# A change to a kernel

A Trainium2 kernel in raw Bass. Each change is traced through the code before it is run; then its result is given, and at the end why.

## The inputs

The reference program's inputs, by name, type and shape:

~~~text
x: float32 [4, 1024, 512]
ctx_768: float32 [4, 2048, 384]
mask_BxS_bf1: bool [4, 1024]
mask_BxS2_bf1: bool [4, 2048]
L0_attn_Wq: float32 [512, 512]
L0_attn_bq: float32 [512]
L0_attn_Wk: float32 [512, 512]
L0_attn_bk: float32 [512]
L0_attn_Wv: float32 [512, 512]
L0_attn_bv: float32 [512]
L0_attn_Wo: float32 [512, 512]
L0_attn_bo: float32 [512]
L0_xattn_Wq: float32 [512, 128]
L0_xattn_Wk: float32 [384, 128]
L0_xattn_Wv: float32 [384, 512]
L0_xattn_W_film_in: float32 [512, 1024]
L0_xattn_b_film_in: float32 [1024]
L0_xattn_W_film_out: float32 [512, 1024]
L0_xattn_b_film_out: float32 [1024]
L0_xattn_g_norm_in: float32 [512]
L0_xattn_b_norm_in: float32 [512]
L0_xattn_g_norm_out: float32 [512]
L0_xattn_b_norm_out: float32 [512]
L0_xattn_g_ffn: float32 [512]
L0_xattn_b_ffn: float32 [512]
L0_xattn_W1: float32 [512, 2048]
L0_xattn_b1: float32 [2048]
L0_xattn_W2: float32 [2048, 512]
L0_xattn_b2: float32 [512]
L0_xattn_log_dt: float32 [512]
L0_xattn_A_re: float32 [512, 64]
L0_xattn_A_im: float32 [512, 64]
L0_xattn_C_re: float32 [512, 64]
L0_xattn_C_im: float32 [512, 64]
L0_xattn_D_skip: float32 [512]
L0_xattn_mod_gate: float32 []
L0_ffn_W_exp: float32 [512, 2048]
L0_ffn_b_exp: float32 [2048]
L0_ffn_up_weights: float32 [11, 1024, 2, 2]
L0_ffn_up_bias: float32 [2048]
L0_ffn_down_weights: float32 [11, 1024, 2, 2]
L0_ffn_W_con: float32 [2048, 512]
L0_ffn_b_con: float32 [512]
L0_ffn_down_bias: float32 [512]
~~~

## The kernel

This version passes the check below. Parts that the changes do not touch are left out, as marked.

~~~python
import math
from contextlib import ExitStack
import numpy as np
import concourse.bass as bass
from concourse import mybir
F32 = mybir.dt.float32
F32R = mybir.dt.float32r
BF16 = mybir.dt.bfloat16
U8 = mybir.dt.uint8
ALU = mybir.AluOpType
ACT = mybir.ActivationFunctionType
AX = mybir.AxisListType
P = 128
B, S, D = 4, 1024, 512
DC = D // P
TILES = B * S // P
TPB = S // P
S2, DV = 2048, 384
VC = DV // P
GC = S2 // P
HEADS, DH = 4, 32
HID = 2048
HC = HID // P
TOPK = 32
NST = 64
EPS = 1e-5
SCALE = 1.0 / math.sqrt(32.0)
BIG = 1.0e30
TAKEN = -3.0e38
class Stage:
    def __init__(self, nc, ctx, name):
        self.nc, self.ctx, self.name, self.sems = nc, ctx, name, []
    def sb(self, name, shape, dt=F32):
        return self.ctx.enter_context(self.nc.sbuf_tensor(f"{self.name}_{name}", shape, dt))
    def psum(self, name, shape, dt=F32):
        return self.ctx.enter_context(self.nc.psum_tensor(f"{self.name}_{name}", shape, dt))
    def sem(self, name):
        self.sems.append(self.ctx.enter_context(self.nc.semaphore(f"{self.name}_{name}")))
        return self.sems[-1]
    def clear(self):
        with self.nc.Block() as block:
            @block.gpsimd
            def _(pool):
                for s in self.sems:
                    pool.sem_clear(s)
def rows(ap, start, n):
    return ap[bass.ds(start, n)]
def mm3(pe, out, w_hi, w_lo, m_hi, m_lo, start, stop):
    pe.matmul(out, w_hi, m_lo, start=start, stop=False)
    pe.matmul(out, w_lo, m_hi, start=False, stop=False)
    return pe.matmul(out, w_hi, m_hi, start=False, stop=stop)
def stage_taps(nc, A, tap_rows, taps_out):
    R = 32
    ROUND = 12582912.0
    LEVELS = 10
    TURN_1 = 6.28125
    TURN_2 = 0.0019350051879882812
    TURN_3 = 2.0 * math.pi - TURN_1 - TURN_2
    G = 16
    with ExitStack() as ctx:
        st = Stage(nc, ctx, "tp")
        sb, psum, sem = st.sb, st.psum, st.sem
        ident = sb("ident", [P, P])
        ldt = sb("ldt", [P, 1])
        dsk = sb("dsk", [P, DC])
        par = sb("par", [P, 4, NST])
        dt = sb("dt", [P, 3])
        dt_bits = sb("dt_bits", [P, 1], mybir.dt.int32)
        z = sb("z", [P, 6, LEVELS, NST])
        z_bits = sb("z_bits", [P, LEVELS, NST], mybir.dt.int32)
        lam = sb("lam", [P, LEVELS // 2, 2, NST])
        big = sb("big", [P, 5, 2, NST])
        w = sb("w", [P, 12, NST])
        ones = sb("ones", [P, NST])
        tab = [sb(f"tab{i}", [P, R, 2, NST]) for i in range(2)]
        tmp = [sb(f"tmp{i}", [P, 2, R // 2, NST]) for i in range(2)]
        tabT = [sb(f"tabT{i}", [P, R, P]) for i in range(2)]
        krow = sb("krow", [R, P, R])
        kd = sb("kd", [P, S])
        kT = sb("kT", [P, 2, P])
        ps_t = psum("ps_t", [P, 2, 4, P])
        ps_k = psum("ps_k", [R, 2, G, R])
        ps_o = psum("ps_o", [P, 2, 512])
        s_id = sem("identity")
        s_ld = sem("loaded")
        s_dsk = sem("skip_loaded")
        s_pow = sem("powers")
        s_tab = [sem(f"table{i}") for i in range(2)]
        s_tr = sem("transposed")
# ... lines 90 to 98 left out
        def grow(eng, table, t, power, n):
            for k in range(n.bit_length() - 1):
# ... lines 101 to 104 left out
                for part, (x, y, op) in enumerate(((pr, pi, ALU.subtract), (pi, pr, ALU.add))):
# ... lines 106 to 110 left out
        with nc.Block() as block:
# ... lines 112 to 190 left out
            def _(dve):
# ... lines 192 to 225 left out
                for c in range(DC):
# ... lines 227 to 254 left out
                    half = LEVELS // 2
                    if c >= 1:
                        dve.wait_ge(s_tab[1], c)
                    tt(lam[:, :, 0, :], X[:, 0:half], CO[:, 0:half], ALU.mult)
                    tt(lam[:, :, 1, :], X[:, 0:half], SI[:, 0:half], ALU.mult)
                    tt(big[:, :, 0, :], X[:, half:], CO[:, half:], ALU.mult)
                    dve.scalar_tensor_tensor(out=big[:, :, 1, :], in0=X[:, half:], scalar=-1.0, in1=SI[:, half:],
# ... lines 262 to 268 left out
                    tt(W[7], W[5], W[6], ALU.subtract)
# ... lines 270 to 284 left out
                    tt(W[5], W[5], W[6], ALU.subtract)
# ... lines 286 to 303 left out
        sb, psum, sem = st.sb, st.psum, st.sem
# ... lines 305 to 531 left out
def stage_attention(nc, A, x1_out, qt_out):
    SLOTS = 4
    with ExitStack() as ctx:
        st = Stage(nc, ctx, "at")
        sb, psum, sem = st.sb, st.psum, st.sem
# ... lines 537 to 633 left out
        with nc.Block() as block:
# ... lines 635 to 669 left out
            def _(pe):
# ... lines 671 to 728 left out
                def scores(b, j):
                    k, i = j % 2, b * TPB + j
                    pe.wait_ge(s_tc, i + 1)
                    pe.wait_ge(s_sc, i)
                    for c in range(DC):
                        last = pe.matmul(ps_s[:, 0:2 * P], tT[:, c, :], xT[:, k, c, :], start=(c == 0), stop=(c == DC - 1))
                    last.then_inc(s_s, 1)
# ... lines 736 to 741 left out
                def cross_q(i):
                    pe.wait_ge(s_x1Tc, i + 1)
                    pe.wait_ge(s_crow, min(i + 3, TILES) if isinstance(i, int) else i + 3)
# ... lines 745 to 748 left out
                def tile(b, j, first, last):
# ... lines 750 to 768 left out
                    if not last:
                        scores(*after(b, j, 1))
                        if not (isinstance(b, int) and i + 2 >= TILES):
# ... lines 772 to 779 left out
                scores(0, 0)
                x_turned(0, 1)
                batches(pe, tile)
                x1_turned(TILES - 1, 1)
                cross_q(TILES - 1)
            @block.scalar
            def _(act):
# ... lines 787 to 807 left out
                def scores_copied(i, k):
                    act.wait_ge(s_s, i + 1)
                    act.wait_ge(s_crow, i + 1)
                    act.activation(sc[:, k, :], ps_s[:, 0:2 * P], ACT.Identity, bias=crow[:, k, :], scale=SCALE).then_inc(s_sc, 1)
                def exponentials(i, k):
                    act.wait_ge(s_mx, i + 1)
                    act.wait_ge(s_att, i)
                    act.activation(p1[:, :], sc[:, k, 64:64 + P], ACT.Exp, bias=mx[:, k, 0:1], accum_out=den[:, k, 0:1])
                    act.activation(p2[0:64, :], sc[0:64, k, 0:P], ACT.Exp, bias=mx[0:64, k, 1:2], accum_out=den[0:64, k, 1:2])
                    act.activation(p2[64:128, :], sc[64:128, k, P:2 * P], ACT.Exp, bias=mx[64:128, k, 1:2],
                                   accum_out=den[64:128, k, 1:2]).then_inc(s_p, 1)
# ... lines 819 to 831 left out
                def tile(b, j, first, last):
# ... lines 833 to 843 left out
                    if not last:
                        scores_copied(i + 1, 1 - k)
                        if not (isinstance(b, int) and i + 2 >= TILES):
                            x_copied(i + 2, k)
                        exponentials(i + 1, 1 - k)
# ... lines 849 to 853 left out
                exponentials(0, 0)
                batches(act, tile)
                x1_copied(TILES - 1)
                q_hi(TILES - 1, 1, TILES // 2 - 1)
                store(TILES - 1, 1)
                for k in range(2):
                    act.wait_ge(s_st[k], 16 * TILES // 2)
                    act.wait_ge(s_sq[k], 32 * TILES // 2)
            @block.vector
            def _(dve):
# ... lines 864 to 880 left out
                def queries_copied(i, k):
                    dve.wait_ge(s_t, i + 1)
                    dve.wait_ge(s_s, i)
                    dve.tensor_scalar(crow[:, k, :], ps_c[:, 0:1], bqk[:, 0:1], SCALE, ALU.add, ALU.mult).then_inc(s_crow, 1)
# ... lines 885 to 910 left out
                def q_lo(i, k):
                    dve.wait_ge(s_qh, i + 1)
                    dve.tensor_tensor(qhl[:, k, 1, :], ps_c[:, P:2 * P], qhl[:, k, 0, :].bitcast(F32), ALU.subtract)\
                       .then_inc(s_ql, 1)
                def tile(b, j, first, last):
# ... lines 916 to 934 left out
                    dve.tensor_scalar(x1[:, k, :], res[:, :], mv[:, 0:1], rstd[:, 0:1], ALU.subtract, ALU.mult)\
# ... lines 936 to 939 left out
                q_lo(TILES - 1, 1)
        st.clear()
def stage_keys(nc, A, kt_out, km_out):
    GROUPS = B * S2 // 512
    with ExitStack() as ctx:
        st = Stage(nc, ctx, "ky")
        sb, psum, sem = st.sb, st.psum, st.sem
# ... lines 947 to 968 left out
        with nc.Block() as block:
# ... lines 970 to 1005 left out
                    if not first:
                        pe.wait_ge(s_lo, g - 1)
                    for c in range(VC):
                        last = pe.matmul(ps_k[:, k, :], wk[:, c, :], cT[:, k, c, :], start=(c == 0), stop=(c == VC - 1))
                    last.then_inc(s_k, 1)
                turn(0, 0, 1)
                turn(1, 1, 1)
                project(0, 0, first=True)
                with pe.Fori(1, GROUPS // 2) as j:
                    turn(2 * j, 0, j + 1)
                    project(2 * j - 1, 1)
                    turn(2 * j + 1, 1, j + 1)
                    project(2 * j, 0)
                project(GROUPS - 1, 1)
            @block.scalar
            def _(act):
                def copies(g, k):
                    if not (isinstance(g, int) and g < 2):
                        act.wait_ge(s_k, g - 1)
                    for c in range(VC):
                        act.wait_ge(s_t, VC * g + c + 1)
                        act.activation(cT[:, k, c, :], ps_t[:, c, :], ACT.Copy).then_inc(s_tc, 1)
                def hi(g, k, stores):
                    act.wait_ge(s_k, g + 1)
                    act.wait_ge(s_st[k], 16 * stores)
                    act.activation(khl[:, k, 0, :], ps_k[:, k, :], ACT.Copy).then_inc(s_hi, 1)
                def store(g, k):
                    act.wait_ge(s_lo, g + 1)
                    act.dma_start(kt_out[:, :, bass.ds(g * 512, 512)].rearrange("h p g -> p h g"),
                                  khl[:, k, :, :].bitcast(F32)).then_inc(s_st[k], 16)
                copies(0, 0)
                copies(1, 1)
                hi(0, 0, 0)
                with act.Fori(1, GROUPS // 2) as j:
                    copies(2 * j, 0)
                    store(2 * j - 2, 0)
                    hi(2 * j - 1, 1, j - 1)
                    copies(2 * j + 1, 1)
                    store(2 * j - 1, 1)
                    hi(2 * j, 0, j)
                store(GROUPS - 2, 0)
                hi(GROUPS - 1, 1, GROUPS // 2 - 1)
                store(GROUPS - 1, 1)
                for k in range(2):
                    act.wait_ge(s_st[k], 16 * GROUPS // 2)
            @block.vector
            def _(dve):
                dve.wait_ge(s_ms, 16)
                dve.tensor_scalar(mask[:, :], mask_u8[:, :], BIG, -BIG, ALU.mult, ALU.add).then_inc(s_mask, 1)
                with dve.Fori(0, GROUPS // 2) as j:
                    for k in range(2):
                        dve.wait_ge(s_hi, 2 * j + k + 1)
                        dve.tensor_tensor(khl[:, k, 1, :], ps_k[:, k, :], khl[:, k, 0, :].bitcast(F32), ALU.subtract).then_inc(s_lo, 1)
        st.clear()
def stage_cross(nc, A, qt_in, kt_in, km_in, ac_out):
    SEGS = 32
    SEG = S2 // SEGS
    KEEP = 3
# ... lines 1064 to 1069 stand in the diff
        sb, psum, sem = st.sb, st.psum, st.sem
        ident = sb("ident", [P, P])
        raw = sb("raw", [P, 2, 2, DV])
        ctx_hl = sb("ctx_hl", [P, 2, GC, DV], F32R)
        ks = sb("ks", [P, HEADS, S2], F32R)
        qs = sb("qs", [P, 2, HEADS, P], F32R)
        ones = sb("ones", [P, 1])
        s_buf = sb("s_buf", [P, 2, HEADS, S2])
        prob = sb("prob", [P, 2, S2])
        cand = sb("cand", [P, HEADS, 2 * BACK])
        cand_b = sb("cand_b", [P, HEADS, NW])
        top = sb("top", [P, 2, HEADS, TOPK])
# ... lines 1082 to 1087 stand in the diff
        rec = sb("rec", [P, HEADS])
        diag = sb("diag", [P, HEADS, P])
        a32 = sb("a32", [P, 2, 4, P])
        aT = sb("aT", [P, 2, GC, P], F32R)
        ac = sb("ac", [P, 2, DV])
        ps_s = psum("ps_s", [P, 4, 512])
        ps_t = psum("ps_t", [P, 2, 4, P])
        ps_ac = psum("ps_ac", [P, DV])
        ps_f = psum("ps_f", [1, HEADS])
        s_const = sem("constants")
        s_raw = [sem(f"raw_loaded{k}") for k in range(2)]
        s_chi = sem("ctx_hi")
        s_clo = sem("ctx_lo")
        s_ks = [sem(f"k_stacked{h}") for h in range(HEADS)]
        s_qs = [sem(f"q_stacked{k}") for k in range(2)]
        s_s = sem("scores_done")
        s_sc = sem("scores_copied")
        s_cand = sem("row_flags_done")
        s_f = sem("flags_summed")
        s_chk = sem("tops_final")
        s_den = sem("denominator")
# ... lines 1109 to 1114 stand in the diff
        s_a32 = sem("attn_copied")
        s_ac = sem("mix_done")
        s_acc_c = sem("mix_copied")
        s_st = [sem(f"mix_stored{k}") for k in range(2)]
        with nc.Block() as block:
            @block.sync
            def _(sp):
                def keys(b, h):
                    if b >= 1:
                        sp.wait_ge(s_s, HEADS * (TPB * b - 1) + h + 1)
                    for q in range(3):
                        sp.dma_start(ks[32 * q:32 * q + 32, h, :].bitcast(F32),
                                     kt_in[q % 2][h * DH:(h + 1) * DH, b * S2:(b + 1) * S2]).then_inc(s_ks[h], 16)
                    sp.dma_start(ks[96:97, h, :].bitcast(F32), km_in[b:b + 1, :]).then_inc(s_ks[h], 16)
                def queries(t):
                    if t >= 2:
                        sp.wait_ge(s_s, HEADS * (t - 1))
                    for q in range(3):
                        sp.dma_start(qs[32 * q:32 * q + 32, t % 2, :, :].bitcast(F32),
                                     qt_in[q // 2].rearrange("(h e) t -> e h t", e=DH)[:, :, t * P:(t + 1) * P]
                                     ).then_inc(s_qs[t % 2], 16)
                def context(b, g):
                    i = 8 * b + g
                    if i >= 2:
                        sp.wait_ge(s_clo, i - 1)
                    sp.dma_start(raw[:, g % 2, :, :],
                                 A["ctx_768"][b][g * 256:(g + 1) * 256, :].rearrange("(n p) v -> p n v", p=P)
                                 ).then_inc(s_raw[g % 2], 16)
                def store(t):
                    sp.wait_ge(s_acc_c, t + 1)
                    sp.dma_start(rows(ac_out, t * P, P), ac[:, t % 2, :]).then_inc(s_st[t % 2], 16)
                sp.wait_ge(s_const, 3)
                queries(0)
                for h in range(HEADS):
                    keys(0, h)
                queries(1)
                context(0, 0)
                context(0, 1)
                for t in range(TILES):
                    b = t // TPB
                    if t + 2 < TILES:
                        queries(t + 2)
                    if t % TPB == TPB - 2 and b + 1 < B:
                        for h in range(HEADS):
                            keys(b + 1, h)
                        context(b + 1, 0)
                        context(b + 1, 1)
                    if t % TPB == 0:
                        for g in range(2, 8):
                            context(b, g)
                    if t >= 1:
                        store(t - 1)
                store(TILES - 1)
                for k in range(2):
                    sp.wait_ge(s_st[k], 16 * TILES // 2)
            @block.gpsimd
            def _(pool):
                pool.memset(ks[96:128, :, :].bitcast(F32), 0.0)
                pool.memset(qs[96:128, :, :, :].bitcast(F32), 1.0)
                pool.drain().then_inc(s_const, 1)
                pool.memset(ident[:, :], 0.0)
                pool.drain()
                pool.affine_select(out=ident[:, :], in_=ident[:, :], compare_op=ALU.not_equal, fill=1.0,
                                   base=0, pattern=[[-1, P]], channel_multiplier=1).then_inc(s_const, 1)
                pool.memset(ones[:, :], 1.0).then_inc(s_const, 1)
                def lo(t, g):
                    pool.wait_ge(s_a32, 4 * t + g + 1)
                    pool.tensor_tensor(aT[:, 1, 4 * g:4 * g + 4, :], a32[:, g % 2, :, :],
                                       aT[:, 0, 4 * g:4 * g + 4, :].bitcast(F32), ALU.subtract).then_inc(s_aTl, 1)
                def context_lo(b, g):
# ... lines 1185 to 1194 stand in the diff
                    lo(t, 0)
                    lo(t, 1)
                    if t % TPB == 0:
                        for g in range(4, 8):
                            context_lo(t // TPB, g)
                lo(TILES - 1, 2)
                lo(TILES - 1, 3)
            @block.tensor
            def _(pe):
                pe.wait_ge(s_const, 3)
                def scores(t, h):
                    n = HEADS * t + h
                    if h == 0:
                        pe.wait_ge(s_qs[t % 2], 48 * (t // 2 + 1))
                    if t % TPB == 0:
                        pe.wait_ge(s_ks[h], 64 * (t // TPB + 1))
                    if n >= 1:
                        pe.wait_ge(s_sc, n)
                    for c in range(4):
                        last = pe.matmul(ps_s[:, c, :], qs[:, t % 2, h, :], ks[:, h, c * 512:(c + 1) * 512], start=True, stop=True)
                    last.then_inc(s_s, 1)
                def sum_flags(t):
                    pe.wait_ge(s_cand, t + 1)
                    if t >= 1:
# ... lines 1219 to 1226 stand in the diff
                            pe.wait_ge(s_a32, 4 * t + 2 * half)
                    for c in range(8):
                        k0 = half * HALF + c * P
                        last = pe.matmul(ps_t[:, c // 4, c % 4, :], s_buf[:, t % 2, h, k0:k0 + P], diag[:, h, :],
                                         start=(h == 0 and c % 4 == 0), stop=(h == HEADS - 1), skip_group_check=True)
                    last.then_inc(s_dg, 1)
                def mix(t):
                    pe.wait_ge(s_aTl, 4 * t + 4)
                    if t % TPB == 0:
                        pe.wait_ge(s_clo, 8 * (t // TPB + 1))
                    if t >= 1:
                        pe.wait_ge(s_acc_c, t)
                    for c in range(GC):
                        last = mm3(pe, ps_ac[:, :], aT[:, 0, c, :], aT[:, 1, c, :],
                                   ctx_hl[:, 0, c, :], ctx_hl[:, 1, c, :], start=(c == 0), stop=(c == GC - 1))
                    last.then_inc(s_ac, 1)
                for h in range(HEADS):
                    scores(0, h)
                scores(1, 0)
                for t in range(TILES):
                    sum_flags(t)
# ... lines 1248 to 1259 stand in the diff
                        scores(t + 2, 0)
                    for h in range(HEADS):
                        turn(t, 1, h)
                mix(TILES - 1)
            @block.scalar
            def _(act):
                def copy(t, h):
                    n = HEADS * t + h
                    act.wait_ge(s_s, n + 1)
                    if t >= 2:
                        act.wait_ge(s_dg, 8 * (t - 2) + 4 + h + 1)
                    act.activation(s_buf[:, t % 2, h, :], ps_s[:, :, :].rearrange("p c n -> p (c n)"), ACT.Copy).then_inc(s_sc, 1)
                def denominators(t):
                    act.wait_ge(s_chk, t + 1)
# ... lines 1274 to 1284 stand in the diff
                        act.wait_ge(s_ac, t)
                    act.activation(aT[:, 0, 4 * g:4 * g + 4, :], ps_t[:, g % 2, :, :], ACT.Copy).then_inc(s_aTh, 1)
                    if 4 * t + g >= 2:
                        act.wait_ge(s_aTl, 4 * t + g - 1)
                    act.activation(a32[:, g % 2, :, :], ps_t[:, g % 2, :, :], ACT.Copy).then_inc(s_a32, 1)
                def mixed(t):
                    act.wait_ge(s_ac, t + 1)
                    if t >= 2:
                        act.wait_ge(s_st[t % 2], 16 * (t // 2))
                    act.activation(ac[:, t % 2, :], ps_ac[:, :], ACT.Copy, scale=1.0 / HEADS).then_inc(s_acc_c, 1)
                def context_hi(b, g):
                    act.wait_ge(s_raw[g % 2], 16 * (4 * b + g // 2 + 1))
                    if b >= 1:
                        act.wait_ge(s_ac, b * TPB)
                    act.activation(ctx_hl[:, 0, 2 * g:2 * g + 2, :], raw[:, g % 2, :, :], ACT.Copy).then_inc(s_chi, 1)
                for h in range(HEADS):
                    copy(0, h)
                copy(1, 0)
                for t in range(TILES):
                    if t + 1 < TILES:
                        copy(t + 1, 1)
# ... lines 1306 to 1322 stand in the diff
                    hi(t, 0)
                    hi(t, 1)
                    if t + 2 < TILES:
                        copy(t + 2, 0)
                    if t % TPB == 0:
                        for g in range(4, 8):
                            context_hi(t // TPB, g)
                hi(TILES - 1, 2)
                hi(TILES - 1, 3)
                mixed(TILES - 1)
            @block.vector
            def _(dve):
                dve.memset(cand[:, :, :], 0.0)
                dve.memset(f_weight[:, 0, :], 1.0)
                dve.memset(f_weight[:, 1, :], 0.0)
                dve.drain()
                dve.memset(f_weight[:, 0, 7:8], 2.0)
                dve.memset(f_weight[:, 1, NW - SEGS:NW], 1.0)
                dve.drain()
                ranks = [cand[:, h, 8:NC].rearrange("p (r g) -> p r g", g=SEGS) for h in range(HEADS)]
                junk = cand_b[:, :, :].rearrange("p h n -> p (h n)").bitcast(BF16).rearrange("p (h a x) -> p h a x", h=HEADS, a=2)
                def scan(t, h, first, last):
                    if first == 0:
                        dve.wait_ge(s_sc, HEADS * t + h + 1)
                    for g in range(first, last):
                        dve.max(out=ranks[h][:, :, g], in_=s_buf[:, t % 2, h, g * SEG:(g + 1) * SEG])
                def rank(t):
                    k = t % 2
                    dve.drain()
                    for h in range(HEADS):
                        dve.max(out=cand[:, h, 0:8], in_=cand[:, h, NW:NC])
                    dve.drain()
                    src = cand[:, :, 0:NW]
                    for r in range(TOPK // 8):
                        for h in range(HEADS):
                            dve.max(out=top[:, k, h, 8 * r:8 * r + 8], in_=src[:, h, :])
                        dve.drain()
                        if r < TOPK // 8 - 1:
                            for h in range(HEADS):
                                dve.match_replace(out=cand_b[:, h, :], in_to_replace=top[:, k, h, 8 * r:8 * r + 8],
                                                  in_values=src[:, h, :], imm_value=TAKEN)
                            dve.drain()
                        src = cand_b[:, :, :]
                    for h in range(HEADS):
                        dve.scalar_tensor_tensor(out=junk[:, h, :, :],
# ... lines 1368 to 1374 stand in the diff
                    left = prob[:, 0, :]
                    doubts = [dve.value_load(flag_i[0:1, h:h + 1], min_val=0, max_val=P * NW * 4) for h in range(HEADS)]
                    for h in range(HEADS):
                        with dve.If(doubts[h] > P * TOPK):
                            src = s_buf[:, k, h, :]
                            for r in range(TOPK // 8):
                                dve.max(out=top[:, k, h, 8 * r:8 * r + 8], in_=src)
                                dve.drain()
                                dve.match_replace(out=left, in_to_replace=top[:, k, h, 8 * r:8 * r + 8], in_values=src,
                                                  imm_value=TAKEN)
                                dve.drain()
                                src = left
                            dve.tensor_scalar(left, left, 0.5 * TAKEN, -2.0 * BIG, ALU.is_ge, ALU.mult)
# ... lines 1388 to 1398 stand in the diff
                    dve.reciprocal(rec[:, :], den[:, :])
                    dve.drain()
                    if t >= 1:
                        dve.wait_ge(s_dg, 8 * t)
                    for h in range(HEADS):
                        dve.tensor_scalar(diag[:, h, :], ident[:, :], rec[:, h:h + 1], None, ALU.mult)
                    dve.drain().then_inc(s_diag, 1)
                for t in range(-1, TILES):
                    more = t + 1 < TILES
                    if more:
                        scan(t + 1, 0, 0, 16)
                    if t >= 0:
                        dve.wait_ge(s_f, t + 1)
                        dve.tensor_copy(flag_i[:, :], ps_f[:, :])
                        dve.drain()
                    if more:
                        scan(t + 1, 0, 16, SEGS)
                    if t >= 0:
                        settle(t)
                    if more:
# ... lines 1419 to 1433 stand in the diff
    NF = 4
    SLOTS = 4
    with ExitStack() as ctx:
        st = Stage(nc, ctx, "fi")
        sb, psum, sem = st.sb, st.psum, st.sem
        ident = sb("ident", [P, P])
        neghalf = sb("neghalf", [P, 1])
        gate = sb("gate", [P, 1])
        wv = sb("wv", [P, VC, D])
        wvT = sb("wvT", [P, DC, DV])
        wfilm = sb("wfilm", [P, DC, 2 * D])
        wf = sb("wf", [P, 2, VC, NF, D], F32R)
        bf = sb("bf", [P, NF, D])
        g_in = sb("g_in", [P, D])
        b_in = sb("b_in", [P, D])
        x1 = sb("x1", [P, SLOTS, D])
        ac = sb("ac", [P, SLOTS, DV])
        mask_u8 = sb("mask_u8", [P, SLOTS, 1], U8)
        mask = sb("mask", [P, SLOTS, 1])
        aT = sb("aT", [P, 2, 2, VC, P], F32R)
        stats = sb("stats", [P, 6])
        mv = sb("mv", [P, 2])
        rstd = sb("rstd", [P, 1])
        xn = sb("xn", [P, SLOTS, D])
        mod = sb("mod", [P, 2, NF, D])
        ps_t = psum("ps_t", [P, 2, 512])
        ps_f = psum("ps_f", [P, NF, D])
        ps_w = psum("ps_w", [P, 2, 512])
        s_const = sem("constants")
        s_ld = sem("weights_loaded")
        s_lo_ = sem("film_out_loaded")
        s_wT = sem("wv_transposed")
        s_wTc = sem("wv_transposed_copied")
        s_fold = sem("folded")
        s_foh = sem("folded_hi")
        s_fol = sem("folded_lo")
        s_in = [sem(f"tile_loaded{k}") for k in range(SLOTS)]
        s_t = sem("ac_transposed")
        s_th = sem("ac_hi")
        s_tl = sem("ac_lo")
        s_f = sem("film_done")
        s_fr = sem("film_read")
        s_var = sem("variance")
        s_rstd = sem("rstd")
        s_xn = sem("normalised")
        s_x = sem("input_done")
        s_st = [sem(f"stored{k}") for k in range(2)]
        def bcast(name, n, off=0):
            return A[name].rearrange("(o n) -> o n", o=1)[:, off:off + n].broadcast_to([P, n])
        def tiles(eng, tile):
            for k in range(SLOTS):
                tile(k, 0, k, k == 0, False)
            with eng.Fori(1, TILES // SLOTS - 1) as j:
                for k in range(SLOTS):
                    tile(SLOTS * j + k, j, k, False, False)
            for k in range(SLOTS):
                tile(TILES - SLOTS + k, TILES // SLOTS - 1, k, False, k == SLOTS - 1)
        with nc.Block() as block:
# ... lines 1492 to 1528 left out
            def _(pe):
# ... lines 1530 to 1539 left out
                for half in range(2):
                    if half:
# ... lines 1542 to 1575 left out
            def _(act):
# ... lines 1577 to 1581 left out
                for f in range(NF):
                    for c in range(VC):
                        act.wait_ge(s_fold, n + 1)
                        act.activation(wf[:, 0, c, f, :], ps_w[:, n % 2, :], ACT.Identity, scale=gate[:, 0:1]).then_inc(s_foh, 1)
# ... lines 1586 to 1606 left out
                def tile(t, j, k, first, last):
                    if not (isinstance(t, int) and t + 2 >= TILES):
# ... lines 1609 to 1617 left out
                store(TILES - 1, SLOTS - 1)
                for k in range(2):
                    act.wait_ge(s_st[k], 48 * TILES // 2)
            @block.vector
            def _(dve):
# ... lines 1623 to 1629 left out
                for f in range(NF):
                    for c in range(VC):
                        dve.wait_ge(s_foh, n + 1)
                        dve.scalar_tensor_tensor(out=wf[:, 1, c, f, :], in0=ps_w[:, n % 2, :], scalar=gate[:, 0:1],
                                                 in1=wf[:, 0, c, f, :].bitcast(F32), op0=ALU.mult, op1=ALU.subtract).then_inc(s_fol, 1)
                        n += 1
                def split(t, k):
                    dve.wait_ge(s_th, t + 1)
                    dve.tensor_tensor(aT[:, k, 1, :, :].rearrange("p c q -> p (c q)"), ps_t[:, k, 0:DV],
                                      aT[:, k, 0, :, :].rearrange("p c q -> p (c q)").bitcast(F32), ALU.subtract).then_inc(s_tl, 1)
# ... lines 1640 to 1647 left out
                def norm(t, k):
                    dve.wait_ge(s_rstd, t + 1)
                    dve.tensor_scalar(xn[:, k, :], x1[:, k, :], mv[:, 0:1], rstd[:, 0:1], ALU.subtract, ALU.mult).then_inc(s_xn, 1)
# ... lines 1651 to 1670 left out
def conv_constants():
    t = np.arange(S // 2)[:, None] + 0.5
    fwd, tw = [], []
    for par in range(2):
# ... lines 1675 to 1677 left out
        half = np.pi * m[0] / (2 * S)
        tw.append([(np.cos(half) + np.sin(half)) / 2, (np.cos(half) - np.sin(half)) / 2])
# ... lines 1680 to 1682 left out
    return {"dft": fwd.astype(np.float32), "idft": inv.astype(np.float32).copy(), "twiddle": tw.astype(np.float32)}
# ... lines 1684 to 1689 left out
def stage_dft(nc, A, xin, taps, y_out):
# ... lines 1691 to 1693 left out
    with ExitStack() as ctx:
        st = Stage(nc, ctx, "df")
        sb, psum, sem = st.sb, st.psum, st.sem
# ... lines 1697 to 1723 left out
        with nc.Block() as block:
# ... lines 1725 to 1741 left out
            def _(pool):
                make_exchange(pool, flip, s_const)
                def sequence(b, last):
                    for q in range(MC):
# ... lines 1746 to 1749 left out
                        pool.tensor_tensor(yo[:, k, 1, :], prod[:, k, 2, :], prod[:, k, 3, :], ALU.subtract)
# ... lines 1751 to 1814 left out
            def _(dve):
                for n in range(4):
                    dve.wait_ge(s_mh, n + 1)
                    dve.tensor_tensor(mats[:, 1, n // 2, n % 2, :, :], raw[:, n % 2, :, :],
                                      mats[:, 0, n // 2, n % 2, :, :].bitcast(F32), ALU.subtract).then_inc(s_ml, 1)
                def fold(n):
# ... lines 1821 to 1824 left out
                    dve.tensor_tensor(uvf[:, 1, :, :], raw[:, 0, :, :], ps_rev[:, :, :], ALU.subtract)
                    dve.drain().then_inc(s_uv, 1)
                def split(n):
                    for i in range(2):
                        dve.wait_ge(s_hi, 2 * n + i + 1)
                        dve.tensor_tensor(uv[:, i, 1, :, :], uvf[:, i, :, :], uv[:, i, 0, :, :].bitcast(F32), ALU.subtract).then_inc(s_lo, 1)
# ... lines 1831 to 1833 left out
                for q in range(MC):
# ... lines 1835 to 1843 left out
                    dve.scalar_tensor_tensor(out=ks[:, q, :], in0=ps[:, k, 0, :], scalar=tw[:, 1, q:q + 1], in1=prod[:, k, 1, :],
                                             op0=ALU.mult, op1=ALU.subtract)
# ... lines 1846 to 1865 left out
def stage_idft(nc, A, y_in, conv_out):
    TC = S // 2 // P
    MC = S // P
    with ExitStack() as ctx:
        st = Stage(nc, ctx, "id")
        sb, psum, sem = st.sb, st.psum, st.sem
# ... lines 1872 to 1900 left out
        with nc.Block() as block:
# ... lines 1902 to 1984 left out
            def _(dve):
                for n in range(4):
                    dve.wait_ge(s_mh, n + 1)
                    dve.tensor_tensor(mats[:, 1, n // 2, n % 2, :, :], mraw[:, n % 2, :, :],
                                      mats[:, 0, n // 2, n % 2, :, :].bitcast(F32), ALU.subtract).then_inc(s_ml, 1)
                def lo(b):
                    for q in range(MC):
                        dve.wait_ge(s_hi, MC * b + q + 1)
                        dve.tensor_tensor(y[:, q, 1, :, :], raw[:, q % 2, :, :], y[:, q, 0, :, :].bitcast(F32), ALU.subtract)\
                           .then_inc(s_lo, 1)
                def batch(b, first, last):
                    for t in range(TC):
# ... lines 1997 to 2004 left out
                        dve.tensor_tensor(out[:, k, 1, :], a_sb[:, k, :], ps[:, k, 1, :], ALU.subtract)
# ... lines 2006 to 2009 left out
def stage_mlp(nc, name, modulated, W_up, b_up, W_down, down_biases, x_in, out, g_ffn=None, b_ffn=None,
# ... lines 2011 to 2017 left out
    with ExitStack() as ctx:
        st = Stage(nc, ctx, name)
        sb, psum, sem = st.sb, st.psum, st.sem
# ... lines 2021 to 2082 left out
        with nc.Block() as block:
# ... lines 2084 to 2122 left out
            def _(pool):
# ... lines 2124 to 2140 left out
                def bias(g, slot, q):
# ... lines 2142 to 2156 left out
                for q in range(Q):
# ... lines 2158 to 2160 left out
                    bias(0, 0, q)
                def group(g, slot, first, last):
                    for n in range(HC):
                        pool.wait_ge(s_gh, HC * g + n + 1)
                        lo, hi = act_hl[:, n % 2, 1, :], act_hl[:, n % 2, 0, :]
                        pool.tensor_tensor(lo, g32[:, :], hi.bitcast(F32), ALU.subtract).then_inc(s_gl, 1)
# ... lines 2167 to 2174 left out
                        if not last:
# ... lines 2176 to 2179 left out
                            if phase == 1 and q >= 1 and q <= Q:
                                bias(g + 1, 1 - slot, q - 1)
# ... lines 2182 to 2249 left out
            def _(act):
# ... lines 2251 to 2271 left out
                for m in range(PIECES):
                    raw = xt[:, 1, m % Q, :]
                    act.wait_ge(s_raw[m % Q], 16 * (m // Q + 1))
                    if m < PIECES // 2:
                        c, q = m // Q, m % Q
                        act.activation(w1[:, 0, c, q * D:(q + 1) * D], raw, ACT.Identity,
                                       scale=gf[:, c:c + 1] if modulated else 1.0).then_inc(s_whi, 1)
# ... lines 2279 to 2285 left out
                def group(g, slot, first, last):
                    for n in range(HC):
                        act.wait_ge(s_m1, HC * g + n + 1)
                        act.wait_ge(s_gl, HC * g + n)
                        act.activation(g32[:, :], ps_h[:, n % 2, :], ACT.Gelu,
                                       bias=b1[:, n:n + 1]).then_inc(s_g, 1)
# ... lines 2292 to 2304 left out
                for k in range(2):
                    act.wait_ge(s_st[k], 16 * TILES // 2)
            @block.vector
            def _(dve):
# ... lines 2309 to 2322 left out
                def norm_p(g, slot, q):
                    i = Q * g + q
                    dve.wait_ge(s_tr, i)
                    if modulated:
                        dve.wait_ge(s_rstd["p"], i + 1)
                        dve.tensor_scalar(h[:, :], xt[:, slot, q, :], mv["p"][:, 0:1], rstd["p"][:, 0:1],
                                          ALU.subtract, ALU.mult).then_inc(s_h, 1)
# ... lines 2330 to 2332 left out
                def lo(g, slot, q):
                    dve.wait_ge(s_hi, Q * g + q + 1)
                    dve.tensor_tensor(hT[:, slot, 1, :, q * P:(q + 1) * P], ps_t[:, q % 2, :].rearrange("p (c t) -> p c t", c=DC),
                                      hT[:, slot, 0, :, q * P:(q + 1) * P].bitcast(F32), ALU.subtract).then_inc(s_hT, 1)
# ... lines 2337 to 2342 left out
                def norm_e(g, slot, q):
# ... lines 2344 to 2346 left out
                    dve.tensor_scalar(e[:, q % 2, :], xt[:, slot, q, :], mv["e"][:, 0:1], rstd["e"][:, 0:1],
                                      ALU.subtract, ALU.mult).then_inc(s_n1, 1)
# ... lines 2349 to 2351 left out
                def norm_f(g, q):
                    dve.wait_ge(s_rstd["f"], Q * g + q + 1)
                    dve.tensor_scalar(e[:, q % 2, :], e[:, q % 2, :], mv["f"][:, 0:1], rstd["f"][:, 0:1],
                                      ALU.subtract, ALU.mult).then_inc(s_n2, 1)
                for m in range(PIECES):
                    raw = xt[:, 1, m % Q, :]
                    dve.wait_ge(s_whi, m + 1)
                    if m < PIECES // 2 and modulated:
                        c, q = m // Q, m % Q
                        dve.scalar_tensor_tensor(out=w1[:, 1, c, q * D:(q + 1) * D], in0=raw, scalar=gf[:, c:c + 1],
                                                 in1=w1[:, 0, c, q * D:(q + 1) * D].bitcast(F32), op0=ALU.mult,
                                                 op1=ALU.subtract).then_inc(s_wlo, 1)
                    else:
# ... lines 2365 to 2369 left out
                        dve.tensor_tensor(w_lo, raw, w_hi.bitcast(F32), ALU.subtract).then_inc(s_wlo, 1)
# ... lines 2371 to 2470 left out
~~~

## The check

Each version is built for the chip and then run in the instruction-level simulator with its race detector on. The run must end, and the outputs must be finite and agree with the reference within bounds. A version can fail by a data race, a semaphore race, a deadlock, NaN or inf, wrong values, a read of memory that it has not written, or a refusal by the build. The simulator fills memory that was never written with NaN and refuses most reads of bytes that still belong to an earlier tile.

## Change 1, to the kernel above

~~~diff
--- before.py
+++ after.py
@@ -1064,6 +1064,9 @@
     NW = 8 + KEEP * SEGS
     NC = 8 + 8 * SEGS
     BACK = NC - NW
+    STEEP = 2.0 ** 96
+    TINY = 2.0 ** -60
+    HUGE = 2.0 ** 30
     HALF = S2 // 2
     with ExitStack() as ctx:
         st = Stage(nc, ctx, "xa")
@@ -1082,6 +1085,8 @@
         f_weight = sb("f_weight", [P, 2, NW])
         flag = sb("flag", [P, 2, HEADS])
         flag_i = sb("flag_i", [1, HEADS], mybir.dt.int32)
+        square = sb("square", [P, 2])
+        cut = sb("cut", [P, 2])
         nmax = sb("nmax", [P, 2, HEADS])
         e_top = sb("e_top", [P, HEADS, TOPK])
         den = sb("den", [P, HEADS])
@@ -1109,6 +1114,8 @@
         s_diag = sem("diagonals_done")
         s_exp = sem("exponentials_done")
         s_sel = sem("selected")
+        s_below = sem("distances_done")
+        s_off = sem("others_lowered")
         s_dg = sem("head_turned")
         s_aTh = sem("attn_hi")
         s_aTl = sem("attn_lo")
@@ -1185,10 +1192,15 @@
                     pool.wait_ge(s_chi, 8 * b + g + 1)
                     pool.tensor_tensor(ctx_hl[:, 1, 2 * g:2 * g + 2, :], raw[:, g % 2, :, :],
                                        ctx_hl[:, 0, 2 * g:2 * g + 2, :].bitcast(F32), ALU.subtract).then_inc(s_clo, 1)
+                def lower(t, h):
+                    pool.wait_ge(s_below, 2 * t + h + 1)
+                    pool.tensor_tensor(s_buf[:, t % 2, h, :], s_buf[:, t % 2, h, :], prob[:, h, :], ALU.subtract).then_inc(s_off, 1)
                 for t in range(TILES):
                     if t >= 1:
                         lo(t - 1, 2)
                         lo(t - 1, 3)
+                    lower(t, 0)
+                    lower(t, 1)
                     if t % TPB == 0:
                         for g in range(4):
                             context_lo(t // TPB, g)
@@ -1219,8 +1231,10 @@
                         pe.wait_ge(s_chk, t)
                     pe.matmul(ps_f[:, :], ones[:, :], flag[:, t % 2, :], start=True, stop=True).then_inc(s_f, 1)
                 def turn(t, half, h):
-                    if half == 0:
-                        pe.wait_ge(s_sel, HEADS * t + h + 1)
+                    if half == 0 and h < 2:
+                        pe.wait_ge(s_exp, HEADS * t + 2 * h + 1)
+                    if half == 0 and h >= 2:
+                        pe.wait_ge(s_sel, 2 * t + h - 1)
                     if h == 0:
                         pe.wait_ge(s_diag, t + 1)
                         if 4 * t + 2 * half >= 1:
@@ -1248,12 +1262,11 @@
                     if t + 1 < TILES:
                         scores(t + 1, 1)
                         scores(t + 1, 2)
+                        scores(t + 1, 3)
                     if t >= 1:
                         mix(t - 1)
                     turn(t, 0, 0)
                     turn(t, 0, 1)
-                    if t + 1 < TILES:
-                        scores(t + 1, 3)
                     turn(t, 0, 2)
                     turn(t, 0, 3)
                     if t + 2 < TILES:
@@ -1274,11 +1287,20 @@
                     for h in range(HEADS):
                         act.activation(e_top[:, h, :], top[:, t % 2, h, :], ACT.Exp, bias=nmax[:, t % 2, h:h + 1], scale=SCALE,
                                        accum_out=den[:, h:h + 1]).then_inc(s_den, 1)
+                def below(t, h):
+                    if t >= 1:
+                        act.wait_ge(s_sel, 2 * (t - 1) + h + 1)
+                    act.activation(prob[:, h, :], s_buf[:, t % 2, h, :], ACT.Relu, bias=cut[:, h:h + 1],
+                                   scale=-STEEP).then_inc(s_below, 1)
                 def exponentials(t, h):
-                    if t >= 1 or h >= 2:
-                        act.wait_ge(s_sel, HEADS * t + h - 1)
-                    act.activation(prob[:, h % 2, :], s_buf[:, t % 2, h, :], ACT.Exp, bias=nmax[:, t % 2, h:h + 1],
-                                   scale=SCALE).then_inc(s_exp, 1)
+                    if h < 2:
+                        act.wait_ge(s_off, 2 * t + h + 1)
+                        act.activation(s_buf[:, t % 2, h, :], s_buf[:, t % 2, h, :], ACT.Exp, bias=nmax[:, t % 2, h:h + 1],
+                                       scale=SCALE).then_inc(s_exp, 1)
+                    else:
+                        act.wait_ge(s_off, 2 * t + h - 1)
+                        act.activation(prob[:, h - 2, :], s_buf[:, t % 2, h, :], ACT.Exp, bias=nmax[:, t % 2, h:h + 1],
+                                       scale=SCALE).then_inc(s_exp, 1)
                 def hi(t, g):
                     act.wait_ge(s_dg, 8 * t + 4 * (g // 2) + 4)
                     if t >= 1:
@@ -1306,17 +1328,19 @@
                     if t >= 1:
                         hi(t - 1, 2)
                         hi(t - 1, 3)
-                    denominators(t)
-                    exponentials(t, 0)
-                    exponentials(t, 1)
                     if t + 1 < TILES:
                         copy(t + 1, 2)
+                    denominators(t)
+                    below(t, 0)
+                    if t + 1 < TILES:
+                        copy(t + 1, 3)
+                    below(t, 1)
+                    exponentials(t, 0)
                     exponentials(t, 2)
+                    exponentials(t, 1)
                     exponentials(t, 3)
                     if t >= 1:
                         mixed(t - 1)
-                    if t + 1 < TILES:
-                        copy(t + 1, 3)
                     if t % TPB == 0:
                         for g in range(4):
                             context_hi(t // TPB, g)
@@ -1368,7 +1392,14 @@
                                                  in0=cand[:, h, :].rearrange("p (a x) -> p a x", a=2)[:, :, 0:NW],
                                                  scalar=top[:, k, h, TOPK - 1:TOPK], in1=f_weight[:, :, :],
                                                  op0=ALU.is_ge, op1=ALU.mult, accum_out=flag[:, k, h:h + 1])
+                    dve.tensor_tensor(square[:, :], top[:, k, 0:2, TOPK - 1], top[:, k, 0:2, TOPK - 1], ALU.mult)
                     dve.tensor_scalar(nmax[:, k, :], top[:, k, :, 0], -SCALE, None, ALU.mult)
+                    dve.drain()
+                    dve.scalar_tensor_tensor(out=flag[:, k, 0:2], in0=square[:, :], scalar=TINY * TINY, in1=flag[:, k, 0:2],
+                                             op0=ALU.is_lt, op1=ALU.add)
+                    dve.drain()
+                    dve.scalar_tensor_tensor(out=flag[:, k, 0:2], in0=square[:, :], scalar=HUGE * HUGE, in1=flag[:, k, 0:2],
+                                             op0=ALU.is_gt, op1=ALU.add)
                     dve.drain().then_inc(s_cand, 1)
                 def settle(t):
                     k = t % 2
@@ -1388,11 +1419,16 @@
                             dve.drain()
                             dve.tensor_tensor(s_buf[:, k, h, :], s_buf[:, k, h, :], left, ALU.add)
                             dve.drain()
+                    if t >= 1:
+                        dve.wait_ge(s_below, 2 * t)
+                    dve.tensor_scalar(cut[:, :], top[:, k, 0:2, TOPK - 1], STEEP, -3.0e38, ALU.mult, ALU.max)
+                    dve.drain()
+                    dve.tensor_scalar(cut[:, :], cut[:, :], 3.0e38, None, ALU.min)
                     dve.drain().then_inc(s_chk, 1)
                 def select(t, h):
-                    dve.wait_ge(s_exp, HEADS * t + h + 1)
+                    dve.wait_ge(s_exp, HEADS * t + (2 if h == 2 else 4))
                     dve.scalar_tensor_tensor(out=s_buf[:, t % 2, h, :], in0=s_buf[:, t % 2, h, :],
-                                             scalar=top[:, t % 2, h, TOPK - 1:TOPK], in1=prob[:, h % 2, :],
+                                             scalar=top[:, t % 2, h, TOPK - 1:TOPK], in1=prob[:, h - 2, :],
                                              op0=ALU.is_ge, op1=ALU.mult).then_inc(s_sel, 1)
                 def diagonals(t):
                     dve.wait_ge(s_den, HEADS * (t + 1))
@@ -1419,15 +1455,13 @@
                         scan(t + 1, 1, 0, SEGS)
                     if t >= 0:
                         diagonals(t)
-                        select(t, 0)
-                        select(t, 1)
                     if more:
                         scan(t + 1, 2, 0, SEGS)
+                        scan(t + 1, 3, 0, SEGS)
                     if t >= 0:
                         select(t, 2)
                         select(t, 3)
                     if more:
-                        scan(t + 1, 3, 0, SEGS)
                         rank(t + 1)
         st.clear()
 def stage_film(nc, A, x1_in, ac_in, xin_out, so_out, sh_out):
~~~

### Trace

1. Hunks in order.
- Constants `STEEP`, `TINY`, `HUGE`.
- New SBUF `square`, `cut`, each [P,2] fp32.
- New semaphores `s_below`, `s_off`.
- Pool: `lower(t, 0)` and `lower(t, 1)` change `s_buf` heads 0 and 1 from `prob`.
- PE: `turn` waits on `s_exp` for heads 0, 1 and on `s_sel` for 2, 3; `scores(t+1, 3)` moves ahead of `mix`.
- ACT: `below` added; `exponentials` in place for heads 0, 1, into `prob[h-2]` for 2, 3; new order, copies moved.
- DVE `rank`: `square`, two additions into `flag[:, k, 0:2]`.
- DVE `settle`: `cut`. `select` only for heads 2, 3, waits on 4t+2 and 4t+4.
- DVE loop: selects 0, 1 gone, `scan(t+1, 3)` ahead of the selects.

2. Operands. The new buffers add 16 bytes per partition. `lower` has only SBUF operands, so the rule that GpSimd cannot touch PSUM is kept. TINY² = 2^-120 and HUGE² = 2^60 are normal fp32. `cut[:, h:h+1]` is a [P,1] bias like `nmax`. All shapes match: [P,2] against `top[:, k, 0:2, TOPK - 1]`, [P,2048] in `lower`.

3. Counts. ACT issues exponentials 0, 2, 1, 3, so `s_exp` reaches 4t+1, +2, +3, +4 for those heads. `turn` waits 4t+2h+1: 4t+1 for head 0, 4t+3 for head 1. `select` waits 4t+2 for head 2, 4t+4 for head 3. `s_sel` now rises twice a tile; `2 * t + h - 1` gives 2t+1 and 2t+2. At t=15 heads 2, 3 wait for 31 and 32. Every count names the right head.

4. Are `prob` reuses ordered? `below(t, h)` overwrites `prob[h]`; the old reader is `select(t-1, h+2)`, and `2 * (t - 1) + h + 1` is its increment. Pool's read in `lower(t, h)` ends before `s_off` reaches 2t+h+1. `exponentials(t, h+2)` waits `2 * t + h - 1` in its own h, namely 2t+1 for head 2 and 2t+2 for head 3, before overwriting it. The fallback in `settle(t)` writes `left = prob[:, 0, :]`; DVE has already run `select(t-1, 2)`, reached through `s_exp`, thus after Pool's read.

5. Are `s_buf` heads 0 and 1 ordered? `copy` raises `s_sc`; DVE scans; `settle` ends with a drain carrying `s_chk`. ACT's `denominators(t)` waits `s_chk` t+1, then `below` reads. Pool waits `s_below` 2t+h+1, writes, raises `s_off`; ACT waits it and exponentiates in place; PE waits `s_exp`. The removed `s_sel` wait for heads 0, 1 covered a DVE write that is gone. Overwrite by `copy(t+2, h)` still waits `8 * (t - 2) + 4 + h + 1` in its own t, the second-half turn of that head. Pool's adjacent instructions write different bytes and are elementwise on each core's own partitions.

6. Small buffers. `cut` is written in `settle(t)` after `s_below` ≥ 2t, so both readers of t-1 have finished; a drain separates the two writes, and another carries `s_chk`. In `rank`, a drain follows the accumulator outputs into `flag`, `square` and `nmax`, and another stands between the two in-place additions. PE's earlier use of the same `flag` half was awaited by `s_f`. `den`: `denominators(t)` follows `s_chk` t+1, issued after `diagonals(t-1)` drained. `top` and `nmax` of the other half are rewritten in `rank(t+1)`, after `select(t, 3)` saw all exponentials of t, so ACT's reads at t-1 are behind it.

7. Does the new order lock? At t=0: PE sums flags, then scores (1,1), (1,2), (1,3), each needing the copy before it; ACT makes copy(1,1), copy(1,2) before waiting on `s_chk`. DVE's `settle(0)` needs `s_f` and the scores of head 0, both available. `below(0,0)` follows, then copy(1,3), whose score needs only copy(1,2). Pool's two `lower` calls stand before `context_lo`, which needs `context_hi`, issued later by ACT: no reverse need. DVE scans (1,3) before selecting; copy(1,3) needs no `s_sel` of tile 0. Exponentials need only `s_off`.
A middle trip t=8: Pool begins with `lo(7,2)`, `lo(7,3)`, fed by ACT's `hi(7,2)`, `hi(7,3)`, which precede `copy(9,2)` and need PE's finished turn(7,1) and Pool's earlier `lo(7,0)`, `lo(7,1)`. Hence `mix(7)` gets its 32, and `mixed(7)` its increment. `below(8,0)` waits `s_sel` 15 from DVE's trip 7. `copy(9,3)` waits for turn(7,1,3), finished on PE.
At t=31 no further scores or scans are wanted, and `lower(31, ·)` precedes the final `lo` calls. No cycle shows.

8. Values. For ordinary scores `cut = thr·2^96` is exact. ScalarE's scale and bias are, per the Trainium skill's ScalarE page, one fused multiply-add, so a score at the threshold gives 0 and a higher one is clipped by Relu. Near |thr| = 2^-60, one ulp is about 2^-84, giving 2^12 after STEEP: enough for exp to vanish. Smaller or larger |thr| adds one to `flag`, so `doubts[h] > P * TOPK` sends that head to the exact branch, whose rejected scores get -2e30 added. Its threshold is the refreshed `top`, read afterwards by `cut`.

9. What of masked keys? `-BIG` enters through `ks`, so s = -1e30 and -STEEP·s is about 7.9e58, beyond fp32: `prob` holds +inf. Fallback rejects do the same. Then s - inf = -inf in `lower`, and Exp gives 0; the skill page names -Inf→0 for exp. Could NaN arise? `cut` is clamped to ±3e38, so no inf - inf in the affine step. PE reads only the exponentials. The outputs stay finite; but infinities exist in `prob` and `s_buf` on the way. The stated demand is on outputs; whether the simulator also refuses an intermediate infinity is not stated by the Trainium skill.

10. Weighing. No race, miscount or cycle was found. The riskiest new access is the overwrite of `prob[h]` by `below` and then by `exponentials(t, h+2)`; `act.wait_ge(s_sel, 2 * (t - 1) + h + 1)` and `act.wait_ge(s_off, 2 * t + h - 1)` close it. The remaining risk is the deliberate overflow of masked scores, which would show as an infinity on the way. The forecast is a pass, with E as the main alternative.

Verdict before the run: it passes the check (chance of passing: 66 in 100).

### Result

The version produced NaN or inf.

~~~text
NonfiniteError: dt.float32@xa_s_buf_set:[[16384, 128], [1, 2048]]_scaled_and_biased has 258048 nonfinite elements, 98.4375%
~~~

## Trying a fix

Step 9 found it. The message's 258048 of 262144 elements is 2016 of 2048 per row, all but TOPK: likely `below` after a fallback, where `-2.0 * BIG` times `-STEEP` overflows. Masked keys overflow alike, so both constants must shrink; the steep scale must stay.

~~~diff
--- before.py
+++ after.py
@@ -1052,5 +1052,5 @@
             def _(dve):
                 dve.wait_ge(s_ms, 16)
-                dve.tensor_scalar(mask[:, :], mask_u8[:, :], BIG, -BIG, ALU.mult, ALU.add).then_inc(s_mask, 1)
+                dve.tensor_scalar(mask[:, :], mask_u8[:, :], 2.0 ** 30, -2.0 ** 30, ALU.mult, ALU.add).then_inc(s_mask, 1)
                 with dve.Fori(0, GROUPS // 2) as j:
                     for k in range(2):
@@ -1416,5 +1416,5 @@
                                 dve.drain()
                                 src = left
-                            dve.tensor_scalar(left, left, 0.5 * TAKEN, -2.0 * BIG, ALU.is_ge, ALU.mult)
+                            dve.tensor_scalar(left, left, 0.5 * TAKEN, -2.0 * HUGE, ALU.is_ge, ALU.mult)
                             dve.drain()
                             dve.tensor_tensor(s_buf[:, k, h, :], s_buf[:, k, h, :], left, ALU.add)
~~~

A masked key now scores about -2^30 and a rejected masked one about -3·2^30; times 2^96 that is at most about 2.6e38, inside fp32, and `lower` and Exp stay finite. Exp of either is still 0. No wait or buffer changes. Risks are a left-out user of the key mask that needs 1e30, scores near 2^30 in size, or a race or wrong value that the first fault hid. A pass is likelier. Chance of passing: 80 in 100.

The patched version passed the check.

The pass confirms that smaller offsets remove the overflow with no wait changed; neither edit was tested alone, and the patched version was not run on a chip. It cures the fault. "the steep scale must stay" is too strong: a smaller `STEEP` could serve with a larger `TINY`, but with `BIG` kept `STEEP` would have to fall to about 2^26 and `TINY` rise to 2^5 or more, so that far more heads could take the exact branch. The 2.6e38 of the try leaves out the bias `cut`. Given up is range: a rejected masked score with a threshold near +2^30 still overflows, and a score of size 2^32 can unless its threshold is of that size and sign too.

## Why change 1 failed

The rule is the message's: a nonfinite value in the scaled and biased input, before the function is applied, is refused. Before the change, heads 0 and 1 met only `scale=SCALE` in `exponentials`, which keeps even -3e30 near -5.3e29. On a chip, the Trainium skill's ScalarE page gives exp(-Inf) = 0, which speaks for the later Exp and not for the Relu, so the harm is unclear; the failing version was not run there.

The trace in hindsight. Step 9 reached the overflow, "about 7.9e58, beyond fp32", and added "Fallback rejects do the same". It then dismissed it with "The stated demand is on outputs", and step 10 forecast a pass. The check also lists "NaN or inf" among the ways a version fails, without limiting it to outputs. That spoke against the dismissal before the run.

Step 9 named infinities only in `prob` and `s_buf`; the message places the first one a stage earlier, in the affine of the activation. Step 8 sent extreme thresholds to "the exact branch" without multiplying its -2e30 by `STEEP`, although every fallback on heads 0 and 1 passes through `below`. The patched version changed no wait or count and passed, so the tracing of steps 3 to 7 is not contradicted.

To carry over. When a change multiplies scores by a steep constant, multiply the largest sentinel in that buffer by it, fallback values included, add the bias, and compare with fp32's maximum. In this check an infinity in an activation's scaled and biased input fails even if a later Exp would turn it into 0.
